# Filler matmuls on the TensorEngine in the prologue, the pipeline fill and drain rounds, and the head of the attention/FFN kernel

A Trainium2 kernel in raw Bass, reviewed for correctness before it was run.

## The reference

~~~python
import numpy as np
import jax
import jax.numpy as jnp
def _softmax(x, axis=-1):
    return jax.nn.softmax(x, axis=axis)
def _gelu(x):
    return jax.nn.gelu(x, approximate=True)
def _silu(x):
    return jax.nn.silu(x)
def _sigmoid(x):
    return jax.nn.sigmoid(x)
def _layernorm(x, axis=-1, eps=1e-05):
    m = jnp.mean(x, axis=axis, keepdims=True)
    v = jnp.var(x, axis=axis, keepdims=True)
    return (x - m) / jnp.sqrt(v + eps)
def _scatter_add(tgt, idx, src, axis=0):
    return tgt.at[idx].add(src)
def _segment_sum(src, seg, n):
    return jax.ops.segment_sum(src, seg, n)
kernel_name = 'mk_adj_ffn_d2_adj_r2_054f98'
def setup_inputs(seed: int=0):
    np.random.seed(seed)
    _w = jnp.asarray
    def _rec_inputs():
        import jax
        import jax.numpy as jnp
        _gk = jax.random.key(seed)
        x = 7.22e-05 + 1 * jax.random.normal(jax.random.fold_in(_gk, 1), (64, 128, 128), jnp.float32)
        _a = jax.random.bernoulli(jax.random.fold_in(_gk, 2), 0.125, (64, 128, 128))
        _a = jnp.logical_or(_a, jnp.swapaxes(_a, -1, -2))
        _a = jnp.logical_or(_a, jnp.eye(128, dtype=bool))
        adj = _a.astype(jnp.int32)
        return (x, adj)
    x, adj = _rec_inputs()
    def _L0_gnn_setup():
        import jax, jax.numpy as jnp
        import numpy as np
        NEG_INF = -1000000000.0
        LEAKY_ALPHA = 0.2
        key = jax.random.key(seed)
        k1, k2, k3, k4 = jax.random.split(key, 4)
        B, N, Din, Dout = (16, 1024, 128, 128)
        h = jax.random.normal(k1, (B, N, Din), dtype=jnp.float32)
        adj = jax.random.randint(k2, (B, N, N), 0, 2, dtype=jnp.int32)
        W = jax.random.normal(k3, (Din, Dout), dtype=jnp.float32) * (1.0 / np.sqrt(Din))
        a = jax.random.normal(k4, (2 * Dout,), dtype=jnp.float32) * (1.0 / np.sqrt(2 * Dout))
        return {'h': h, 'adj': adj, 'W': W, 'a': a}
    _L0_gnn_all = _L0_gnn_setup()
    _L0_gnn_in = {k: v for k, v in _L0_gnn_all.items() if k in ('W', 'a')}
    del _L0_gnn_all
    def _L0_ffn_setup():
        import jax, jax.numpy as jnp
        import numpy as np
        E, D, H, TOP_K = (6, 128, 128, 2)
        ROUTER_H = D // 2
        key = jax.random.key(seed)
        ks = jax.random.split(key, 12)
        s = 1.0 / np.sqrt(D)
        sh = 1.0 / np.sqrt(H)
        sr = 1.0 / np.sqrt(ROUTER_H)
        return {'features': jax.random.normal(ks[0], (8, 2048, D), dtype=jnp.float32), 'router_w1': jax.random.uniform(ks[1], (D, ROUTER_H), jnp.float32, -s, s), 'router_b1': jnp.zeros((ROUTER_H,), jnp.float32), 'router_w2': jax.random.uniform(ks[2], (ROUTER_H, E), jnp.float32, -sr, sr), 'router_b2': jnp.zeros((E,), jnp.float32), 'expert_w1': jax.random.uniform(ks[3], (E, D, H), jnp.float32, -s, s), 'expert_b1': jnp.zeros((E, H), jnp.float32), 'expert_w2': jax.random.uniform(ks[4], (E, H, H), jnp.float32, -sh, sh), 'expert_b2': jnp.zeros((E, H), jnp.float32), 'expert_w3': jax.random.uniform(ks[5], (E, H, D), jnp.float32, -sh, sh), 'expert_b3': jnp.zeros((E, D), jnp.float32)}
    _L0_ffn_all = _L0_ffn_setup()
    _L0_ffn_in = {k: v for k, v in _L0_ffn_all.items() if k in ('router_w1', 'router_b1', 'router_w2', 'router_b2', 'expert_w1', 'expert_b1', 'expert_w2', 'expert_b2', 'expert_w3', 'expert_b3')}
    del _L0_ffn_all
    def _L1_gnn_setup():
        import jax, jax.numpy as jnp
        import numpy as np
        NEG_BIG = -9000000000000000.0
        key = jax.random.key(seed)
        k1, k2, k3, k4 = jax.random.split(key, 4)
        B, N, FIN, FOUT = (8, 1024, 128, 128)
        inp = jax.random.normal(k1, (B, N, FIN), dtype=jnp.float32)
        adj = jax.random.randint(k2, (B, N, N), 0, 2, dtype=jnp.int32)
        W = jax.random.normal(k3, (FIN, FOUT), dtype=jnp.float32) * (1.414 / np.sqrt(FIN))
        a = jax.random.normal(k4, (2 * FOUT, 1), dtype=jnp.float32) * 0.1
        return {'input': inp, 'adj': adj, 'W': W, 'a': a}
    _L1_gnn_all = _L1_gnn_setup()
    _L1_gnn_in = {k: v for k, v in _L1_gnn_all.items() if k in ('W', 'a')}
    del _L1_gnn_all
    def _L1_ffn_setup():
        import math
        import jax, jax.numpy as jnp
        import numpy as np
        CAPACITY_FACTOR = 1.25
        TOP_K = 2
        LN_EPS = 1e-05
        def _layer_norm(x, gamma, beta):
            mu = jnp.mean(x, axis=-1, keepdims=True)
            var = jnp.var(x, axis=-1, keepdims=True)
            return (x - mu) * jax.lax.rsqrt(var + LN_EPS) * gamma + beta
        key = jax.random.key(seed)
        ks = jax.random.split(key, 4)
        B, S, D, F, E = (8, 2048, 128, 256, 8)
        x = jax.random.normal(ks[0], (B, S, D), dtype=jnp.float32)
        Wr = jax.random.normal(ks[1], (D, E), dtype=jnp.float32) / np.sqrt(D)
        br = jnp.zeros((E,), jnp.float32)
        W1 = jax.random.normal(ks[2], (E, D, F), dtype=jnp.float32) / np.sqrt(D)
        b1 = jnp.zeros((E, F), jnp.float32)
        W2 = jax.random.normal(ks[3], (E, F, D), dtype=jnp.float32) / np.sqrt(F)
        b2 = jnp.zeros((E, D), jnp.float32)
        gamma = jnp.ones((D,), jnp.float32)
        beta = jnp.zeros((D,), jnp.float32)
        return {'x': x, 'Wr': Wr, 'br': br, 'W1': W1, 'b1': b1, 'W2': W2, 'b2': b2, 'gamma': gamma, 'beta': beta}
    _L1_ffn_all = _L1_ffn_setup()
    _L1_ffn_in = {k: v for k, v in _L1_ffn_all.items() if k in ('Wr', 'br', 'W1', 'b1', 'W2', 'b2', 'gamma', 'beta')}
    del _L1_ffn_all
    return {'x': x, 'adj': adj, 'L0_gnn_W': _L0_gnn_in['W'], 'L0_gnn_a': _L0_gnn_in['a'], 'L0_ffn_router_w1': _L0_ffn_in['router_w1'], 'L0_ffn_router_b1': _L0_ffn_in['router_b1'], 'L0_ffn_router_w2': _L0_ffn_in['router_w2'], 'L0_ffn_router_b2': _L0_ffn_in['router_b2'], 'L0_ffn_expert_w1': _L0_ffn_in['expert_w1'], 'L0_ffn_expert_b1': _L0_ffn_in['expert_b1'], 'L0_ffn_expert_w2': _L0_ffn_in['expert_w2'], 'L0_ffn_expert_b2': _L0_ffn_in['expert_b2'], 'L0_ffn_expert_w3': _L0_ffn_in['expert_w3'], 'L0_ffn_expert_b3': _L0_ffn_in['expert_b3'], 'L1_gnn_W': _L1_gnn_in['W'], 'L1_gnn_a': _L1_gnn_in['a'], 'L1_ffn_Wr': _L1_ffn_in['Wr'], 'L1_ffn_br': _L1_ffn_in['br'], 'L1_ffn_W1': _L1_ffn_in['W1'], 'L1_ffn_b1': _L1_ffn_in['b1'], 'L1_ffn_W2': _L1_ffn_in['W2'], 'L1_ffn_b2': _L1_ffn_in['b2'], 'L1_ffn_gamma': _L1_ffn_in['gamma'], 'L1_ffn_beta': _L1_ffn_in['beta']}
def reference(x, adj, L0_gnn_W, L0_gnn_a, L0_ffn_router_w1, L0_ffn_router_b1, L0_ffn_router_w2, L0_ffn_router_b2, L0_ffn_expert_w1, L0_ffn_expert_b1, L0_ffn_expert_w2, L0_ffn_expert_b2, L0_ffn_expert_w3, L0_ffn_expert_b3, L1_gnn_W, L1_gnn_a, L1_ffn_Wr, L1_ffn_br, L1_ffn_W1, L1_ffn_b1, L1_ffn_W2, L1_ffn_b2, L1_ffn_gamma, L1_ffn_beta):
    import jax
    import jax.numpy as jnp
    def _L0_gnn_ref(h, adj, W, a):
        import jax, jax.numpy as jnp
        import numpy as np
        NEG_INF = -1000000000.0
        LEAKY_ALPHA = 0.2
        Wh = jnp.einsum('bnd,de->bne', h, W)
        Dout = Wh.shape[-1]
        a1, a2 = (a[:Dout], a[Dout:])
        f_i = Wh @ a1
        f_j = Wh @ a2
        e = f_i[:, :, None] + f_j[:, None, :]
        e = jax.nn.leaky_relu(e, negative_slope=LEAKY_ALPHA)
        e = jnp.where(adj > 0, e, NEG_INF)
        alpha = jax.nn.softmax(e, axis=-1)
        out = jnp.einsum('bij,bjd->bid', alpha, Wh)
        return jax.nn.elu(out)
    def _L0_ffn_ref(features, router_w1, router_b1, router_w2, router_b2, expert_w1, expert_b1, expert_w2, expert_b2, expert_w3, expert_b3):
        import jax, jax.numpy as jnp
        import numpy as np
        E, D, H, TOP_K = (6, 128, 128, 2)
        ROUTER_H = D // 2
        rh = jax.nn.relu(features @ router_w1 + router_b1)
        expert_logits = jax.nn.softmax(rh @ router_w2 + router_b2, axis=-1)
        top_w, top_i = jax.lax.top_k(expert_logits, TOP_K)
        routing_weights = jax.nn.softmax(top_w, axis=-1)
        h1 = jax.nn.relu(jnp.einsum('bsd,edh->bseh', features, expert_w1) + expert_b1)
        h2 = jax.nn.relu(jnp.einsum('bseh,ehf->bsef', h1, expert_w2) + expert_b2)
        expert_out = jnp.einsum('bsef,efo->bseo', h2, expert_w3) + expert_b3
        sel = jnp.take_along_axis(expert_out, top_i[:, :, :, None], axis=2)
        combined = jnp.sum(sel * routing_weights[..., None], axis=2)
        return combined
    def _L1_gnn_ref(input, adj, W, a):
        import jax, jax.numpy as jnp
        import numpy as np
        NEG_BIG = -9000000000000000.0
        alpha = 0.2
        h = jnp.matmul(input, W)
        F = h.shape[-1]
        a1, a2 = (a[:F, 0], a[F:, 0])
        s1 = jnp.einsum('bnf,f->bn', h, a1)
        s2 = jnp.einsum('bnf,f->bn', h, a2)
        e = s1[:, :, None] + s2[:, None, :]
        e = jax.nn.leaky_relu(e, negative_slope=alpha)
        e = jnp.where(adj > 0, e, NEG_BIG)
        attention = jax.nn.softmax(e, axis=2)
        h_prime = jnp.matmul(attention, h)
        return jax.nn.elu(h_prime)
    def _L1_ffn_ref(x, Wr, br, W1, b1, W2, b2, gamma, beta):
        import math
        import jax, jax.numpy as jnp
        import numpy as np
        CAPACITY_FACTOR = 1.25
        TOP_K = 2
        LN_EPS = 1e-05
        def _layer_norm(x, gamma, beta):
            mu = jnp.mean(x, axis=-1, keepdims=True)
            var = jnp.var(x, axis=-1, keepdims=True)
            return (x - mu) * jax.lax.rsqrt(var + LN_EPS) * gamma + beta
        B, S, D = x.shape
        E = Wr.shape[1]
        N = B * S
        K = TOP_K
        logits = jnp.mean(x, axis=1) @ Wr + br
        routing_weights = jax.nn.softmax(logits, axis=-1)
        capacity = float(math.ceil(N * CAPACITY_FACTOR / E))
        expected_loads = routing_weights.sum(axis=0) * (N / B)
        scale = jnp.where(expected_loads > capacity, capacity / expected_loads, 1.0)
        routing_weights = jax.nn.softmax(routing_weights * scale, axis=-1)
        rw_tok = jnp.broadcast_to(routing_weights[:, None, :], (B, S, E)).reshape(N, E)
        top_w, top_i = jax.lax.top_k(rw_tok, K)
        top_w = jax.nn.softmax(top_w, axis=-1)
        xf = x.reshape(N, D)
        h = jax.nn.gelu(jnp.einsum('nd,edf->enf', xf, W1) + b1[:, None, :], approximate=False)
        y = jnp.einsum('enf,efd->end', h, W2) + b2[:, None, :]
        w_dense = jnp.zeros((N, E), x.dtype).at[jnp.arange(N)[:, None], top_i].add(top_w)
        out = jnp.einsum('ne,end->nd', w_dense, y).reshape(B, S, D)
        out = _layer_norm(out + x, gamma, beta)
        return out
    x = x + _L0_gnn_ref(_layernorm(x, axis=-1), adj, L0_gnn_W, L0_gnn_a)
    x = x + _L0_ffn_ref(_layernorm(x, axis=-1), L0_ffn_router_w1, L0_ffn_router_b1, L0_ffn_router_w2, L0_ffn_router_b2, L0_ffn_expert_w1, L0_ffn_expert_b1, L0_ffn_expert_w2, L0_ffn_expert_b2, L0_ffn_expert_w3, L0_ffn_expert_b3)
    x = x + _L1_gnn_ref(_layernorm(x, axis=-1), adj, L1_gnn_W, L1_gnn_a)
    x = x + _L1_ffn_ref(_layernorm(x, axis=-1), L1_ffn_Wr, L1_ffn_br, L1_ffn_W1, L1_ffn_b1, L1_ffn_W2, L1_ffn_b2, L1_ffn_gamma, L1_ffn_beta)
    return x
_drawn_inputs = setup_inputs
def setup_inputs(seed=0):
    import zlib
    import numpy as np
    out = dict(_drawn_inputs(seed))
    spreads = {'L0_ffn_router_b1': (0.0, 0.1),
     'L0_ffn_router_b2': (0.0, 0.1),
     'L0_ffn_expert_b1': (0.0, 0.1),
     'L0_ffn_expert_b2': (0.0, 0.1),
     'L0_ffn_expert_b3': (0.0, 0.1),
     'L1_ffn_br': (0.0, 0.1),
     'L1_ffn_b1': (0.0, 0.371),
     'L1_ffn_b2': (0.0, 0.1),
     'L1_ffn_gamma': (1.0, 0.2),
     'L1_ffn_beta': (0.0, 0.1)}
    factors = {}
    for name, (base, spread) in spreads.items():
        noise = np.random.default_rng([zlib.crc32(name.encode()), seed]).standard_normal(out[name].shape)
        drawn = base * np.exp(spread * noise) if base else spread * noise
        out[name] = jnp.asarray(drawn.astype(out[name].dtype))
    for name, factor in factors.items():
        out[name] = (out[name] * factor).astype(out[name].dtype)
    return out
~~~

## The kernel before

This version passed the check below.

Parts that the change does not touch are left out, as marked.

~~~python
import concourse.bass as bass
from concourse import mybir
F32 = mybir.dt.float32
F32R = mybir.dt.float32r
BF16 = mybir.dt.bfloat16
I32 = mybir.dt.int32
U32 = mybir.dt.uint32
ALU = mybir.AluOpType
ACT = mybir.ActivationFunctionType
AX = mybir.AxisListType.X
P = 128
NG = 64
GG = 4
N = NG // GG
GW = GG * P
E0 = 6
RH = 64
E1 = 8
FF = 256
FC = FF // P
SLOPE = 0.2
EPS = 1e-5
MASKED = -5.0e9
LIFT = 2.0 ** 120
JUST_BELOW = -1e-30
CAPACITY = float(-(-NG * P * 5 // (4 * E1)))
SLOTS = 6
ROUTE = 14
SLOT = 2 * GG
STRIDE = 172
WIDE = P + 2
KW = GG * E0
KB = 64 + KW
LEAD = {"norm0": 3, "attn0": 2, "route": 1, "experts": 0, "attn1": -1, "pool": -2}
# ... lines 35 to 45 left out
def norm_stage(nc, name):
    st = {}
    st["stats"] = nc.alloc_sbuf_tensor(name + "_stats", [P, GG, 6], F32)
    st["turn"] = nc.alloc_sbuf_tensor(name + "_turn", [P, 1], F32)
    st["mv"] = nc.alloc_sbuf_tensor(name + "_mean_var", [P, GG, 2], F32)
    st["vare"] = nc.alloc_sbuf_tensor(name + "_var_eps", [P, GG], F32)
    st["rstd"] = nc.alloc_sbuf_tensor(name + "_rstd", [P, GG], F32)
    st["stats_ready"] = nc.alloc_semaphore(name + "_stats_ready")
    st["var_ready"] = nc.alloc_semaphore(name + "_var_ready")
    st["vare_ready"] = nc.alloc_semaphore(name + "_vare_ready")
    st["shift"] = nc.alloc_sbuf_tensor(name + "_shift", [P, GG], F32)
    st["shift0"] = nc.alloc_sbuf_tensor(name + "_shift0", [P, GG], F32)
    st["rstd_ready"] = nc.alloc_semaphore(name + "_rstd_ready")
    st["shift_step"] = nc.alloc_semaphore(name + "_shift_step")
    st["xn_ready"] = nc.alloc_semaphore(name + "_xn_ready")
    st["scaled"] = nc.alloc_semaphore(name + "_scaled")
# ... lines 62 to 96 left out
def attn_stage(nc, name, bank, parts):
    st = {}
    def sb(what, cols=GW, dt=F32):
        return nc.alloc_sbuf_tensor(name + "_" + what, [P, cols], dt)
    def sem(what):
        return nc.alloc_semaphore(name + "_" + what)
# ... lines 103 to 111 left out
    st["wh"] = nc.alloc_sbuf_tensor(name + "_wh", [P, GG, P + 4], F32)
    st["src"] = sb("src", P, BF16)
    st["rest"] = nc.alloc_sbuf_tensor(name + "_rest", [P, GG, 2], F32)
# ... lines 115 to 153 left out
def attn_pe_project(st, pe, g):
# ... lines 155 to 158 left out
    last.then_inc(st["wh_done"], 1)
def attn_pe_rows(st, pe, identb, g):
    pe.wait_ge(st["split_step"], 4 * g + 4)
    pe.transpose(st["bank"].bitcast(BF16)[:, 0:P], st["src"][:, :], identb[:, :]).then_inc(st["rows_done"], 1)
def attn_pe_scores(st, pe, identb, mask, spread, g):
    pe.wait_ge(st["rows_ready"], g + 1)
    pe.matmul(st["bank"][:, :], identb[:, :], mask[:, cols(g)], start=True, stop=False, skip_group_check=True)
# ... lines 166 to 183 left out
def attn_act_xT(st, a, g):
    a.wait_ge(st["xT_done"], g + 1)
    need(a, st["wh_done"], g)
    a.activation(st["xT"][:, :], st["bank"][:, :], ACT.Copy).then_inc(st["xT_ready"], 1)
def attn_act_rows(st, a, g):
    a.wait_ge(st["rows_done"], g + 1)
    need(a, st["z_done"], g)
    a.activation(st["rows"][:, :], st["bank"].bitcast(BF16)[:, 0:P], ACT.Copy).then_inc(st["rows_ready"], 1)
def attn_act_z(st, a, g):
    a.wait_ge(st["z_done"], g + 1)
    need(a, st["elu_ready"], g)
    a.activation(st["lk"][:, :], st["bank"][:, :], ACT.Copy).then_inc(st["z_ready"], 1)
def attn_act_exp(st, a, g):
    a.wait_ge(st["lk_ready"], g + 1)
# ... lines 198 to 203 left out
def attn_act_prT(st, a, g):
    a.wait_ge(st["prT_done"], g + 1)
    need(a, st["x_ready"], g)
    a.activation(st["prT"][:, :], st["bank"][:, :], ACT.Copy).then_inc(st["prT_ready"], 1)
def attn_act_elu(st, a, g):
    a.wait_ge(st["y_ready"], g + 1)
# ... lines 210 to 220 left out
def attn_dve_max(st, v, g):
# ... lines 222 to 225 left out
    need(v, st["pr_ready"], g)
    v.tensor_reduce(st["nm"][:, :], tiles(st["lk"][:, :]), AX, ALU.max, negate=True).then_inc(st["nm_ready"], 1)
def attn_dve_y(st, v, g):
    v.wait_ge(st["agg_done"], g + 1)
# ... lines 230 to 237 left out
def attn_pool_split(st, p, zero, g):
# ... lines 239 to 246 left out
    p.tensor_tensor(part_of(st, 2), st["rest"][:, :, :], part_of(st, 1), ALU.subtract).then_inc(st["split_step"], 1)
def attn_pool_residual(st, p, x, src, const_ready, g):
    settle(p, const_ready)
    p.wait_ge(st["elu_ready"], g + 1)
    p.tensor_tensor(x[:, cols(g)], src, st["prT"][:, :], ALU.add).then_inc(st["x_ready"], 1)
def build(nc, A, out):
    def sb(name, shape, dt=F32):
        return nc.alloc_sbuf_tensor(name, shape, dt)
    def sem(name):
        return nc.alloc_semaphore(name)
    bank = [nc.alloc_psum_tensor("bank%d" % b, [P, GW], F32)[:, :] for b in range(4)]
    wide = nc.alloc_psum_tensor("wide", [P, 4 * GW], F32)
# ... lines 259 to 278 left out
    centre = sb("centre", [P, P])
    spread = sb("spread", [P, 2, GG, P], BF16)
    zero = sb("zero", [P, GG, 2])
    at0 = attn_stage(nc, "at0", b_at0, at0_parts)
# ... lines 283 to 349 left out
    w_dram = nc.dram_tensor("w_scratch", (2, E0, GW), F32).ap()
    br_dram = nc.dram_tensor("br_scratch", (3, E1 * P), BF16).ap()
    hid = [at0["lk"], at0["pr"], p_xn, w2[:, 0:GG, :].rearrange("p a d -> p (a d)")]
    up_bank = [bank[0], bank[1], bank[4], bank[5]]
    down_bank = [[bank[2], bank[3]], [bank[6], bank[7]]]
    res = [at0["xT"], at0["prT"]]
    xb = [at1["xT"], at0["y"]]
# ... lines 357 to 370 left out
    wc_ready = sem("wc_ready")
    spread_step = sem("spread_step")
    level_ready = sem("level_ready")
    b3_zero = sem("b3_zero")
# ... lines 375 to 423 left out
    EARLY = 16 * 6
    SMALL = 16 * 19
    LATE = 16 * 9
    def rounds(eng, body):
# ... lines 428 to 432 left out
        for i in range(N - 3, N + 2):
            body(i, i)
    def chosen(engine, first, count):
        return nc.values_load_multi_w_load_instructions(
            gidx[0:1, bass.ds(first * 2, 2 * count)], engines=(engine,), min_val=0, max_val=E1 - 1,
            skip_runtime_bounds_check_because="clamped to these bounds where gidx is written")[1]
    def live(stage, i0, shift=0):
        return 0 <= i0 + LEAD[stage] + shift < N
    def last(i0):
        return i0 == N - 1 - LEAD["pool"]
    def newest(i, i0, stage):
        lead = LEAD[stage] + 1
        if isinstance(i, int):
            return max(0, min(i + lead, N))
        return i + lead
    with nc.Block() as block:
        @block.sync
        def _(sp):
# ... lines 451 to 465 left out
            def load(g, par):
                settle(sp, const_ready)
                need(sp, x_loaded, 16 * g)
                sp.dma_start(tiles(x[:, cols(g)]), xg[g] if isinstance(g, int) else
                             xg[bass.ds(g, 1)].rearrange("a p t d -> p (a t) d")).then_inc(x_loaded, 16)
                settle(sp, const_ready)
                need(sp, xin_loaded, 16 * g)
                need(sp, at0["xT_done"], g - 1)
                sp.dma_start(tiles(xin[:, par, :]), xg[g] if isinstance(g, int) else
                             xg[bass.ds(g, 1)].rearrange("a p t d -> p (a t) d")).then_inc(xin_loaded, 16)
                settle(sp, const_ready)
                need(sp, adj_loaded, 16 * g)
                need(sp, mask_ready, g - 1)
                sp.dma_start(tiles(adj_in[:, par, :]), ag[g] if isinstance(g, int) else
                             ag[bass.ds(g, 1)].rearrange("a p t d -> p (a t) d")).then_inc(adj_loaded, 16)
            sp.dma_start(at0["w"][:, 0:P], A["L0_gnn_W"]).then_inc(early_loaded, 16)
            sp.dma_start(at1["w"][:, 0:P], A["L1_gnn_W"]).then_inc(early_loaded, 16)
            def weights(g, par):
                settle(sp, const_ready)
                need(sp, h2w_ready, (g - 1) * E0 + 1)
                settle(sp, const_ready)
                sp.wait_ge(wrow_ready, g + 1)
                sp.dma_start(w_dram[par].rearrange("e (t p) -> (e t) p", p=P), wrow[0:KW, :]).then_inc(w_stored, 16)
                settle(sp, const_ready)
                sp.wait_ge(w_stored, 16 * g + 16)
                for e in range(E0):
                    if e > 0:
                        settle(sp, const_ready)
                        need(sp, h2w_ready, (g - 1) * E0 + e + 1)
                    sp.dma_start(wide_w[:, e, :], w_dram[par, e].partition_broadcast(P)).then_inc(w_loaded[e], 16)
# ... lines 496 to 502 left out
            def body(i, i0):
                if i0 >= 2 - LEAD["norm0"] and live("norm0", i0):
                    load(i + 3, (i0 + 1) % 2)
                if live("route", i0):
# ... lines 507 to 528 left out
        def _(p):
            p.memset(b3[:, :], 0.0).then_inc(b3_zero, 1)
            p.memset(ident[:, :], 0.0).then_inc(const_step, 1)
            p.memset(identb[:, :], 0.0).then_inc(const_step, 1)
            p.memset(centre[:, :], -1.0 / P).then_inc(const_step, 1)
            p.wait_ge(const_step, 3)
            for m in (ident, identb):
                p.affine_select(out=m[:, :], in_=m[:, :], compare_op=ALU.not_equal, fill=1.0, base=0,
                                pattern=[[-1, P]], channel_multiplier=1).then_inc(const_ready, 1)
            p.affine_select(out=centre[:, :], in_=centre[:, :], compare_op=ALU.not_equal, fill=1.0 - 1.0 / P, base=0,
                            pattern=[[-1, P]], channel_multiplier=1).then_inc(const_ready, 1)
            p.memset(minus_half[:, :], -0.5).then_inc(const_ready, 1)
            p.memset(eps[:, :], EPS).then_inc(const_ready, 1)
            p.memset(minus_one[:, :], -1.0).then_inc(const_ready, 1)
            p.memset(ones[:, :], 1.0).then_inc(const_ready, 1)
            p.memset(zero[:, :, :], 0.0)
            p.memset(at0["wh"][:, :, 0:1], 1.0).then_inc(ones_ready, 1)
            p.memset(at1["wh"][:, :, 0:1], 1.0).then_inc(ones_ready, 1)
            p.memset(at0["src"][:, :], 0.0).then_inc(spread_step, 1)
            p.memset(at1["src"][:, :], 0.0).then_inc(spread_step, 1)
            p.memset(spread[:, :, :, :], 0.0).then_inc(spread_step, 1)
            for q in range(3):
                p.wait_ge(spread_step, 3 + q)
                p.affine_select(out=spread[:, :, :, :].rearrange("p w t d -> p (w t) d"),
                                in_=spread[:, :, :, :].rearrange("p w t d -> p (w t) d"),
                                compare_op=ALU.not_equal, fill=1.0, base=-q,
                                pattern=[[-16, 2 * GG], [0, P]], channel_multiplier=1).then_inc(spread_step, 1)
            def later_constants():
                p.memset(level[:, :, :], JUST_BELOW).then_inc(const_step, 1)
# ... lines 558 to 568 left out
            def body(i, i0):
                if live("attn0", i0):
                    attn_pool_split(at0, p, zero, i + 2)
                if live("attn1", i0):
# ... lines 573 to 575 left out
                if live("attn1", i0, -1) and not last(i0):
                    attn_pool_residual(at1, p, x, xe[:, i0 % 2, :], const_ready, i - 2)
                if live("attn1", i0) and i0 != N:
                    attn_pool_split(at1, p, zero, i - 1)
# ... lines 580 to 588 left out
                if live("route", i0, 1):
                    norm_root(rn, p, eps, minus_half, i + 2, rn["xn_ready"])
                if i0 == -LEAD["norm0"]:
                    later_constants()
                if i0 == N:
# ... lines 594 to 619 left out
        def _(a):
            with nc.allow_non_contiguous_dma(reason="bias columns, once"):
# ... lines 622 to 634 left out
                a.dma_start(w3[:, :, :], A["L0_ffn_expert_w3"].rearrange("e d h -> d e h"))\
                    .then_inc(small_loaded, 16)
            a.wait_ge(const_ready, 5)
            a.activation(at0["nm"][:, :], eps[:, :], ACT.Copy)
            def relu2(n, e):
# ... lines 640 to 642 left out
            def relu1(n, e):
                a.wait_ge(l1_done, n + 1)
                a.activation(h1[:, e % 2, :], b_h1[:, :], ACT.Relu, bias=b1[:, e:e + 1]).then_inc(h1_ready, 1)
            def x_tile(g):
                return lambda t: x[:, bass.ds(g * GW + t * P, P)]
            def buf_tile(buf):
                return lambda t: buf[:, t * P:(t + 1) * P]
            def pooled(g):
                a.wait_ge(p_xnT_done, g + 1)
                for t in range(GG):
                    m = bass.ds(g * GG + t, 1)
                    last = a.activation(xnT3[:, bass.ds(g * GW + t * P, P)], b_pool[:, t * P:(t + 1) * P],
                                        ACT.Copy, accum_out=msum[:, m])
                last.then_inc(xnT3_ready, 1)
            def body(i, i0):
                run = live("experts", i0)
                if i0 == -LEAD["route"]:
                    a.wait_ge(small_loaded, SMALL)
                    a.wait_ge(split_step, 5)
                attn0, attn1, route, pool = (live(k, i0) for k in ("attn0", "attn1", "route", "pool"))
                n = i * E0
                if live("attn1", i0, -1):
                    attn_act_prT(at1, a, i - 2)
                if run:
                    relu2(n, 0)
                    relu1(n + 1, 1)
                if attn0:
                    attn_act_rows(at0, a, i + 2)
                if route:
# ... lines 672 to 677 left out
                if live("attn1", i0, -1):
                    attn_act_elu(at1, a, i - 2)
                if attn0:
                    attn_act_z(at0, a, i + 2)
                if run:
# ... lines 683 to 692 left out
                if run:
                    relu1(n + 3, 3)
                if attn0:
                    attn_act_exp(at0, a, i + 2)
                if route:
                    a.wait_ge(route_step, ROUTE * (i + 1) + 2)
                    a.activation(pe0[:, :, :], lgd[:, :, :], ACT.Exp).then_inc(pe0_ready, 1)
                if run:
                    relu2(n + 3, 3)
                if attn0:
                    attn_act_prT(at0, a, i + 2)
                if run:
# ... lines 705 to 713 left out
                if run:
                    relu2(n + 4, 4)
                if attn0:
                    attn_act_elu(at0, a, i + 2)
                if run:
# ... lines 719 to 721 left out
                if pool and i0 < N:
                    pooled(i - 2)
                if live("attn0", i0, 1):
                    attn_act_xT(at0, a, i + 3)
                if run:
# ... lines 727 to 754 left out
            def store(g, par):
                settle(a, const_ready)
                a.wait_ge(fin_ready, g + 1)
                dst = outg[g] if isinstance(g, int) else outg[bass.ds(g, 1)].rearrange("a p t d -> p (a t) d")
                a.dma_start(dst, tiles(fin[par][:, :])).then_inc(stored[par], 16)
            def group(g, g0, par):
# ... lines 761 to 779 left out
        def _(v):
            for j, at in enumerate((at0, at1)):
                v.wait_ge(wT_done, j + 1)
                v.tensor_copy(at["wT"][:, :], at["bank"][:, 0:P]).then_inc(wT_ready, 1)
            for j, at in enumerate((at0, at1)):
                v.wait_ge(wa_done, 2)
                v.tensor_copy(at["w"][:, P:WIDE], b_misc[:, 2 * j:2 * j + 2]).then_inc(wa_ready, 1)
            for j, at in enumerate((at0, at1)):
                v.wait_ge(wc_done, j + 1)
                v.tensor_copy(at["wc"][:, :], at["bank"][:, 0:WIDE]).then_inc(wc_ready, 1)
            def split_w1():
                v.wait_ge(early_loaded, EARLY)
# ... lines 792 to 898 left out
            def measure(st, g, source_ready, value, src=None):
                settle(v, const_ready)
                v.wait_ge(source_ready, value)
                need(v, st["var_ready"], g)
                norm_measure(st, v, src or x_tile(g), g, st["xn_ready"] if st in (rn, pn) else st["rstd_ready"])
            def body(i, i0):
                run = live("experts", i0)
                n = i * E0
                attn0, attn1, route, pool = (live(k, i0) for k in ("attn0", "attn1", "route", "pool"))
                if attn0:
                    attn_dve_wh(at0, v, i + 2)
                if route:
                    need(v, r_xnT_done, i + 1)
                    norm_apply(rn, v, buf_tile(r_xn), x_tile(i + 1), i + 1)
                if i0 == -LEAD["route"]:
                    split_b3()
                if live("route", i0, -1):
# ... lines 916 to 935 left out
                if live("attn1", i0, -1):
                    attn_dve_elu(at1, v, i - 2)
                    if last(i0):
                        v.wait_ge(at1["elu_ready"], N)
                        v.tensor_tensor(x[:, cols(N - 1)], xe[:, i0 % 2, :], at1["prT"][:, :], ALU.add)\
                            .then_inc(at1["x_ready"], 1)
                if attn0:
                    attn_dve_max(at0, v, i + 2)
                if live("norm0", i0):
# ... lines 945 to 951 left out
                if pool:
# ... lines 953 to 955 left out
                    if i0 >= N:
                        v.wait_ge(p_xnT_done, i - 2)
                        norm_apply(pn, v, buf_tile(p_xn), x_tile(i - 2), i - 2)
                if i0 == -LEAD["norm0"]:
                    split_w1()
                if route:
                    route_first(i + 1)
                if route:
                    route_rank(i + 1)
                if attn0:
                    attn_dve_y(at0, v, i + 2)
                if run:
                    weigh(n + 3, i, 3)
                if route:
                    route_weights(i + 1)
                if i0 == -LEAD["route"]:
                    weight_rows(i + 1)
                if attn0:
                    attn_dve_elu(at0, v, i + 2)
                    settle(v, const_ready)
                    v.wait_ge(at0["elu_ready"], i + 3)
                    v.tensor_tensor(x[:, cols(i + 2)], x[:, cols(i + 2)], at0["prT"][:, :], ALU.add)\
# ... lines 978 to 982 left out
                if live("route", i0, 1):
                    measure(rn, i + 2, at0["x_ready"], i + 3)
                if route and i0 != -LEAD["route"]:
                    weight_rows(i + 1)
                if run:
# ... lines 988 to 990 left out
            rounds(v, body)
            count = [0]
            def step(ins):
                count[0] += 1
                ins.then_inc(head_dve, 1)
                v.wait_ge(head_dve, count[0])
            def h(j, w=E1):
                return hd[:, j, 0:w]
            def minus_max(src, j):
                step(v.tensor_reduce(h(j, 1), src, AX, ALU.max, negate=True))
            def softmax_end(e, dst, j, nth):
                v.wait_ge(head_act, nth)
# ... lines 1003 to 1033 left out
            def tail_sum(g, par):
# ... lines 1035 to 1037 left out
                need(v, fin_ready, g - 1)
                for t in range(GG):
                    s = slice(t * P, (t + 1) * P)
                    last = v.scalar_tensor_tensor(sm[par][:, s], down_bank[par][t // 2][:, (t % 2) * 2 * P:(t % 2) * 2 * P + P],
                                                  gw[:, bass.ds(GG * g + t, 1)], res[par][:, s], ALU.mult, ALU.add)
                last.then_inc(mixed, 1)
                v.wait_ge(mixed, g + 1)
                for t in range(GG):
                    s = slice(t * P, (t + 1) * P)
                    last = v.scalar_tensor_tensor(sm[par][:, s], down_bank[par][t // 2][:, (t % 2) * 2 * P + P:(t % 2) * 2 * P + 2 * P],
                                                  gw[:, bass.ds(GG * g + t + NG, 1)], sm[par][:, s], ALU.mult, ALU.add)
                last.then_inc(sum_ready, 1)
                settle(v, const_ready)
                v.wait_ge(sum_ready, g + 1)
                norm_measure(fn, v, buf_tile(sm[par]), g, fn["xn_ready"])
            def residual(g, par):
                settle(v, const_ready)
                need(v, sum_ready, g - 1)
                for q in range(GG):
                    m = bass.ds(g * GG + q, 1)
                    last = v.tensor_scalar(res[par][:, q * P:(q + 1) * P], x_tile(g)(q), rstd3[:, m], shift3[:, m],
                                           ALU.mult, ALU.add)
                last.then_inc(res_normed, 1)
            def finish(g, par):
                v.wait_ge(scaled_ready, g + 1)
                v.wait_ge(xb_ready, g + 1)
                need(v, stored[par], 8 * (g - par))
                v.tensor_tensor(fin[par][:, :], sm[par][:, :], xb[par][:, :], ALU.add).then_inc(fin_ready, 1)
            def group(g, g0, par):
                residual(g, par)
                if g0 > 0:
                    tail_sum(g - 1, 1 - par)
                if g0 > 1:
                    finish(g - 2, par)
            for g in range(4):
                group(g, g, g % 2)
            with v.Fori(4, N - 1, 2) as g:
                group(g, 4, 0)
                group(g + 1, 5, 1)
            tail_sum(N - 1, 1)
            finish(N - 2, 0)
            norm_apply(fn, v, buf_tile(sm[1]), buf_tile(sm[1]), N - 1)
            finish(N - 1, 1)
        @block.tensor
        def _(pe):
            pe.wait_ge(early_loaded, EARLY)
            pe.wait_ge(const_ready, 3)
            for at in (at0, at1):
                pe.transpose(at["bank"][:, 0:P], at["w"][:, 0:P], ident[:, :]).then_inc(wT_done, 1)
            pe.wait_ge(wT_ready, 2)
            for j, at in enumerate((at0, at1)):
                pe.matmul(b_misc[:, 2 * j:2 * j + 2], at["wT"][:, :], at["a"][:, :], start=True, stop=True)\
                    .then_inc(wa_done, 1)
            pe.wait_ge(wa_ready, 2)
            for at in (at0, at1):
                pe.matmul(at["bank"][:, 0:WIDE], centre[:, :], at["w"][:, :], start=True, stop=True).then_inc(wc_done, 1)
            pe.wait_ge(wc_ready, 2)
            pe.wait_ge(const_ready, 7)
            def layer1(n, g, par, e):
                ws = slice(e * P, (e + 1) * P)
                pe.matmul(b_h1[:, :], w1h[:, ws], xnTh[:, par, :], start=True, stop=False)
                pe.matmul(b_h1[:, :], w1l[:, ws], xnTh[:, par, :], start=False, stop=False)
                pe.matmul(b_h1[:, :], w1h[:, ws], xnTl[:, par, :], start=False, stop=True)\
                    .then_inc(l1_done, 1)
            def layer2(n, e):
                pe.wait_ge(h1_ready, n + 1)
                need(pe, h2_ready, n)
                pe.matmul(b_h2[:, :], w2[:, e, :], h1[:, e % 2, :], start=True, stop=True).then_inc(l2_done, 1)
            def bias3(g):
                pe.wait_ge(wrow_low, g + 1)
                need(pe, x_experts_ready, g)
                pe.matmul(b_out[:, :], wrows[:, :], b3x[:, :, :].rearrange("p t d -> p (t d)"), start=True, stop=False,
                          skip_group_check=True)
            def layer3(n, e):
                pe.wait_ge(h2w_ready, n + 1)
                for t in range(GG):
                    s = slice(t * P, (t + 1) * P)
                    last = pe.matmul(b_out[:, s], h2w[:, e % 2, s], w3[:, e, :], start=False,
                                     stop=(e == E0 - 1), skip_group_check=True)
                last.then_inc(l3_done, 1)
            def weights_transpose(g):
                pe.wait_ge(route_step, ROUTE * (g + 1))
                pe.transpose(b_misc[0:KB, 0:P], wgt[:, :, :].rearrange("p r c -> p (r c)")[:, 0:KB], ident[:, :])\
                    .then_inc(wrow_done, 1)
            def route_transpose(i, i0):
                pe.wait_ge(rn["xn_ready"], i + 2)
                need(pe, wrow_ready, i + 1)
                for t in range(GG):
                    q = slice(t * P, (t + 1) * P)
                    last = pe.transpose(b_misc[:, q], r_xn[:, q], ident[:, :])
                last.then_inc(r_xnT_done, 1)
            def route_hidden(g, par):
                pe.wait_ge(xnTh_ready, g + 1)
                pe.wait_ge(xnTl_ready, g + 1)
                pe.matmul(b_misc[0:RH, :], rw1h[:, :], xnTh[:, par, :], start=True, stop=False)
                pe.matmul(b_misc[0:RH, :], rw1l[:, :], xnTh[:, par, :], start=False, stop=False)
                pe.matmul(b_misc[0:RH, :], rw1h[:, :], xnTl[:, par, :], start=False, stop=True)\
                    .then_inc(rh_done, 1)
            def route_logits(g):
                pe.wait_ge(rh_ready, g + 1)
                for t in range(GG):
                    last = pe.matmul(b_misc[:, t * E0:(t + 1) * E0], rh[:, t * P:(t + 1) * P], rw2[:, :],
                                     start=True, stop=True)
                last.then_inc(lg_done, 1)
            def pool_transpose(i, i0):
                g = i - 2
                pe.wait_ge(pn["xn_ready"], g + 1)
                need(pe, xnT3_ready, g)
                for t in range(GG):
                    q = slice(t * P, (t + 1) * P)
                    last = pe.transpose(b_pool[:, q], p_xn[:, q], ident[:, :])
                last.then_inc(p_xnT_done, 1)
            def body(i, i0):
                run = live("experts", i0)
                attn0, attn1, route, pool = (live(k, i0) for k in ("attn0", "attn1", "route", "pool"))
                par = i0 % 2
                n = i * E0
                if i0 == -LEAD["attn0"]:
                    pe.wait_ge(spread_step, 6)
                    pe.wait_ge(ones_ready, 2)
                if i0 == -LEAD["route"]:
                    pe.wait_ge(small_loaded, SMALL)
                    pe.wait_ge(split_step, 5)
                if i0 == 0:
                    pe.wait_ge(split_step, 12)
                if run:
                    layer2(n, 0)
                if live("attn1", i0, -1):
                    need(pe, at0["wh_ready"], newest(i, i0, "attn0"))
                    attn_pe_aggregate(at1, pe, i - 2)
                if live("experts", i0, -1):
                    layer3(n - 1, E0 - 1)
                if run:
                    layer1(n + 1, i, par, 1)
                if attn0:
                    attn_pe_rows(at0, pe, identb, i + 2)
                if route:
                    route_transpose(i, i0)
                if run:
                    layer2(n + 1, 1)
                if attn0:
                    pe.wait_ge(mask_ready, i + 3)
                    attn_pe_scores(at0, pe, identb, mask, spread, i + 2)
                if run:
                    layer1(n + 2, i, par, 2)
                    bias3(i)
                if attn1:
                    attn_pe_transpose_x(at1, pe, ident, xe[:, (i0 + 1) % 2, :], i - 1, x_experts_ready, i)
                if run:
                    layer3(n, 0)
                if route:
                    route_hidden(i + 1, 1 - par)
                if run:
                    layer2(n + 2, 2)
                    layer1(n + 3, i, par, 3)
                if attn1:
                    need(pe, at1["y_ready"], newest(i - 1, i0 - 1, "attn1"))
                    attn_pe_project(at1, pe, i - 1)
                if run:
                    layer3(n + 1, 1)
                if route:
                    route_logits(i + 1)
                if attn0:
                    attn_pe_transpose_probs(at0, pe, ident, i + 2)
                if run:
                    layer2(n + 3, 3)
                    layer1(n + 4, i, par, 4)
                if attn1:
                    attn_pe_rows(at1, pe, identb, i - 1)
                if run:
                    layer3(n + 2, 2)
                if attn0:
                    need(pe, at1["wh_ready"], newest(i, i0, "attn1"))
                    attn_pe_aggregate(at0, pe, i + 2)
                if run:
                    layer2(n + 4, 4)
                    layer1(n + 5, i, par, 5)
                if attn1:
                    attn_pe_scores(at1, pe, identb, mask, spread, i - 1)
                if run:
                    layer3(n + 3, 3)
                if pool:
                    pool_transpose(i, i0)
                if live("attn0", i0, 1):
                    attn_pe_transpose_x(at0, pe, ident, xin[:, (i0 + 1) % 2, :], i + 3, xin_loaded, 16 * (i + 3) + 16)
                if route:
                    weights_transpose(i + 1)
                if run:
                    layer2(n + 5, 5)
                if live("experts", i0, 1):
                    pe.wait_ge(xnTl_ready, i + 2)
                    layer1(n + 6, i + 1, 1 - par, 0)
                if run:
                    layer3(n + 4, 4)
                if live("attn0", i0, 1):
                    need(pe, at0["y_ready"], newest(i, i0, "attn0"))
                    attn_pe_project(at0, pe, i + 3)
                if attn1:
                    attn_pe_transpose_probs(at1, pe, ident, i - 1)
            rounds(pe, body)
            pe.wait_ge(late_loaded, LATE)
            pe.wait_ge(xnT3_ready, N)
            pe.matmul(b_misc[0:NG, 0:E1], msum[:, :], wr[:, :], start=True, stop=True).then_inc(head_pe, 1)
            pe.wait_ge(head_dve, 5)
            pe.matmul(b_misc[0:NG, 0:E1], ones[0:NG, 0:NG], hd[:, 4, :], start=True, stop=True)\
                .then_inc(head_pe, 1)
            pe.wait_ge(head_diag, 2)
            pe.matmul(b_misc[:, 0:2 * NG], ones[0:NG, :], diag[:, 2:4, :].rearrange("p a b -> p (a b)"),
                      start=True, stop=True).then_inc(head_pe, 1)
            pe.wait_ge(head_diag, 4)
            pe.matmul(b_at1[:, 0:2 * NG], ones[0:NG, :], diag[:, 0:2, :].rearrange("p a b -> p (a b)"),
                      start=True, stop=True).then_inc(head_pe, 1)
            pe.wait_ge(gidx_ready, 1)
            pe.wait_ge(brow_zero, 2)
            pe.wait_ge(brow_loaded, 16)
            def up(m, slot, g_even):
                t = slot % GG
                need(pe, gelu_ready, m - 3)
                pe.wait_ge(w1_loaded[slot], 16 * g_even + 32)
                for j in range(2 * FC):
                    k, c = j // FC, j % FC
                    last = pe.matmul(up_bank[t][:, j * P:(j + 1) * P], w1c[:, slot, k, c * P:(c + 1) * P],
                                     xnT3[:, bass.ds(m * P, P)], start=True, stop=True, skip_group_check=True)
                last.then_inc(up_done, 1)
            def down(m, gpar, t, experts):
                pe.wait_ge(gelu_ready, m + 1)
                for k in range(2):
                    at = (2 * (t % 2) + k) * P
                    pe.matmul(down_bank[gpar][t // 2][:, at:at + P], onesb[:, :],
                              b2row[:, bass.ds(experts[k], 1), :].rearrange("p a d -> p (a d)"),
                              start=True, stop=False, skip_group_check=True)
                    for c in range(FC):
                        j = FC * k + c
                        last = pe.matmul(down_bank[gpar][t // 2][:, at:at + P], hid[t][:, j * P:(j + 1) * P],
                                         W2[:, bass.ds(experts[k], 1), c * P:(c + 1) * P].rearrange("p a d -> p (a d)"),
                                         start=False, stop=(c == FC - 1), skip_group_check=True)
                last.then_inc(down_done, 1)
            def group(g, g0, gpar):
                g_even = g - gpar
                early = 2 if g0 > 0 else 0
                picked = chosen(mybir.EngineType.PE, GG * g - early, 2 + early)
                pairs_of = [picked[2 * q:2 * q + 2] for q in range(2 + early)]
                for t in range(GG):
                    up(GG * g + t, GG * gpar + t, g_even)
                    if t < 2 and g0 > 0:
                        down(GG * g + t - 2, 1 - gpar, t + 2, pairs_of[t])
                    if t == 2:
                        need(pe, sum_ready, g - 1)
                    if t == 2 and g0 == 0:
                        pe.wait_ge(gw_ready, 1)
                    if t >= 2:
                        down(GG * g + t - 2, gpar, t - 2, pairs_of[t - 2 + early])
            for g in range(4):
                group(g, g, g % 2)
            with pe.Fori(4, N - 1, 2) as g:
# ... lines 1293 to 1297 left out
_INS = ["x", "adj", "L0_gnn_W", "L0_gnn_a", "L0_ffn_router_w1", "L0_ffn_router_b1", "L0_ffn_router_w2",
# ... lines 1299 to 1301 left out
def kernel(**inputs):
# ... lines 1303 to 1307 left out
    for name in _INS:
        a = _np.ascontiguousarray(inputs[name])
        arrays["in_" + name] = a
        args[name] = nc.dram_tensor("in_" + name, a.shape, mybir.dt.from_np(a.dtype), kind="ExternalInput").ap()
    out = nc.dram_tensor("out_0", (NG, P, P), F32, kind="ExternalOutput").ap()
# ... lines 1313 to 1316 left out
~~~

## The change

The change keeps the PE array busy while it would otherwise wait, so that its clock gate stays open at the full rate. Discarded bf16 matmuls of `identb` against `identb` or a slice of `spread` are issued before the first weights arrive, in the fill rounds (`i0 < 0`), in the drain rounds (`i0 >= N`) and between the small matmuls of the head. The fill work writes `b_pool`, which the pool stage does not use yet. The drain and head work writes `b_h1`, which the experts no longer use.

~~~diff
--- before.py
+++ after.py
@@ -1079,10 +1079,22 @@
             norm_apply(fn, v, buf_tile(sm[1]), buf_tile(sm[1]), N - 1)
             finish(N - 1, 1)
         @block.tensor
         def _(pe):
+            def busy(bank, count):
+                for _ in range(count):
+                    pe.matmul(bank[:, 0:2 * P], identb[:, :], spread[:, 0, 0:2, :].rearrange("p t d -> p (t d)"),
+                              start=True, stop=True, skip_group_check=True)
+            def busy_fill(i0, count):
+                if i0 < 0:
+                    busy(b_pool, count)
+            def busy_drain(i0, count):
+                if i0 >= N:
+                    busy(b_h1, count)
+            pe.wait_ge(const_ready, 3)
+            for _ in range(24):
+                pe.matmul(b_pool[:, 0:P], identb[:, :], identb[:, :], start=True, stop=True, skip_group_check=True)
             pe.wait_ge(early_loaded, EARLY)
-            pe.wait_ge(const_ready, 3)
             for at in (at0, at1):
                 pe.transpose(at["bank"][:, 0:P], at["w"][:, 0:P], ident[:, :]).then_inc(wT_done, 1)
             pe.wait_ge(wT_ready, 2)
             for j, at in enumerate((at0, at1)):
@@ -1162,16 +1174,21 @@
                     pe.wait_ge(split_step, 12)
                 if run:
                     layer2(n, 0)
                 if live("attn1", i0, -1):
+                    busy_drain(i0, 3)
                     need(pe, at0["wh_ready"], newest(i, i0, "attn0"))
                     attn_pe_aggregate(at1, pe, i - 2)
                 if live("experts", i0, -1):
                     layer3(n - 1, E0 - 1)
                 if run:
                     layer1(n + 1, i, par, 1)
                 if attn0:
+                    if i0 == -LEAD["attn0"]:
+                        pe.wait_ge(spread_step, 6)
+                    busy_fill(i0, 12)
                     attn_pe_rows(at0, pe, identb, i + 2)
+                    busy_fill(i0, 3)
                 if route:
                     route_transpose(i, i0)
                 if run:
                     layer2(n + 1, 1)
@@ -1181,30 +1198,38 @@
                 if run:
                     layer1(n + 2, i, par, 2)
                     bias3(i)
                 if attn1:
+                    busy_drain(i0, 3)
                     attn_pe_transpose_x(at1, pe, ident, xe[:, (i0 + 1) % 2, :], i - 1, x_experts_ready, i)
                 if run:
                     layer3(n, 0)
                 if route:
+                    busy_fill(i0, 6)
                     route_hidden(i + 1, 1 - par)
+                    busy_fill(i0, 4)
                 if run:
                     layer2(n + 2, 2)
                     layer1(n + 3, i, par, 3)
                 if attn1:
                     need(pe, at1["y_ready"], newest(i - 1, i0 - 1, "attn1"))
+                    busy_drain(i0, 3)
                     attn_pe_project(at1, pe, i - 1)
                 if run:
                     layer3(n + 1, 1)
                 if route:
                     route_logits(i + 1)
                 if attn0:
+                    busy_fill(i0, 16 if i0 == -LEAD["attn0"] else 0)
                     attn_pe_transpose_probs(at0, pe, ident, i + 2)
+                    busy_fill(i0, 3)
                 if run:
                     layer2(n + 3, 3)
                     layer1(n + 4, i, par, 4)
                 if attn1:
+                    busy_drain(i0, 10)
                     attn_pe_rows(at1, pe, identb, i - 1)
+                    busy_drain(i0, 2)
                 if run:
                     layer3(n + 2, 2)
                 if attn0:
                     need(pe, at1["wh_ready"], newest(i, i0, "attn1"))
@@ -1216,11 +1241,15 @@
                     attn_pe_scores(at1, pe, identb, mask, spread, i - 1)
                 if run:
                     layer3(n + 3, 3)
                 if pool:
+                    busy_drain(i0, 18 if i0 == N else 30)
                     pool_transpose(i, i0)
+                    busy_drain(i0, 4)
                 if live("attn0", i0, 1):
+                    busy_fill(i0, 5)
                     attn_pe_transpose_x(at0, pe, ident, xin[:, (i0 + 1) % 2, :], i + 3, xin_loaded, 16 * (i + 3) + 16)
+                    busy_fill(i0, 3)
                 if route:
                     weights_transpose(i + 1)
                 if run:
                     layer2(n + 5, 5)
@@ -1237,14 +1266,17 @@
             rounds(pe, body)
             pe.wait_ge(late_loaded, LATE)
             pe.wait_ge(xnT3_ready, N)
             pe.matmul(b_misc[0:NG, 0:E1], msum[:, :], wr[:, :], start=True, stop=True).then_inc(head_pe, 1)
+            busy(b_h1, 6)
             pe.wait_ge(head_dve, 5)
             pe.matmul(b_misc[0:NG, 0:E1], ones[0:NG, 0:NG], hd[:, 4, :], start=True, stop=True)\
                 .then_inc(head_pe, 1)
+            busy(b_h1, 14)
             pe.wait_ge(head_diag, 2)
             pe.matmul(b_misc[:, 0:2 * NG], ones[0:NG, :], diag[:, 2:4, :].rearrange("p a b -> p (a b)"),
                       start=True, stop=True).then_inc(head_pe, 1)
+            busy(b_h1, 6)
             pe.wait_ge(head_diag, 4)
             pe.matmul(b_at1[:, 0:2 * NG], ones[0:NG, :], diag[:, 0:2, :].rearrange("p a b -> p (a b)"),
                       start=True, stop=True).then_inc(head_pe, 1)
             pe.wait_ge(gidx_ready, 1)
~~~

## The check

The check is the build for the chip, then a run in the instruction-level simulator with its race detector on. The run must end, and the outputs must be finite and agree with the reference within bounds. The ways it can end:

A. it passes
B. a data race: two accesses to the same memory (SBUF, PSUM or DRAM) that nothing orders, a PSUM bank conflict among them
C. a semaphore race: a wait that different increments can meet, or an increment or clear that is not ordered with a wait and can change what the wait sees
D. deadlock or hang: instructions wait on each other for ever, whether the build finds the cycle, the simulator stops, or the run times out
E. NaN or inf turns up in an output or on the way
F. wrong values: finite, but they differ from the reference by more than the check allows
G. a read of memory that was never written or still holds another tile's data, or an access out of bounds
H. the build refuses the kernel: no space, an operand or instruction that the hardware rules do not allow, or a check of the builder such as low-precision accumulation
I. the chip stops the program with an error

## The review, before the run

The results of the filler matmuls are never read. Four things can go wrong: their operands may not be ready, their banks may still be in use, they may disturb an open accumulation group, or a moved wait may block.

**Operands, prologue.** The 24 opening matmuls read only `identb`. `pe.wait_ge(const_ready, 3)` now stands before them. Pool's first three `const_ready` increments are the `affine_select`s of `ident`, `identb` and `centre`, so `identb` is complete. The moved wait depends on Pool alone and cannot block.

**Operands, fill rounds.** `busy` also reads `spread[:, 0, 0:2, :]`. Pool writes `spread` with one memset and three `affine_select`s. With the two `src` memsets these take `spread_step` to 6. PE waits for 6 in two places, the old one at the top of `body` and the new one before `busy_fill(i0, 12)`. Both are guarded by `i0 == -LEAD["attn0"]`, which is i0 = -2.

The rounds start earlier, at -3, since `LEAD["norm0"]` is 3 and `later_constants` and `split_w1` run at `i0 == -LEAD["norm0"]`. On PE at i0 = -3:
- `live("attn0", -3, 1)` tests 0 <= -3 + 2 + 1 = 0 < 16, which is true. That branch must run there, because it transposes group 0.
- The branch now begins with `busy_fill(i0, 5)`. As -3 < 0, five matmuls read `spread`, and three more follow the transpose.
- `attn0`, `route`, `attn1`, `pool` and `experts` are all dead, so no other wait in the body comes first.

Before this point PE has waited on `const_ready` 3 and 7, `early_loaded`, `wT_ready`, `wa_ready` and `wc_ready`. The seventh `const_ready` is `p.memset(ones...)`, which stands before the `spread` memset in Pool's program. The other three semaphores come from VectorE copies that wait only on PE. The visible `early_loaded` loads are issued by SP, and no Pool DMA is visible ahead of the `spread` writes. So nothing orders Pool's writes of `spread` before these PE reads. The Trainium skill's "Trainium Architecture — The Big Picture" says that engines run independently and are ordered only by semaphores.

In time, the `spread` memset is probably finished by then, while the three 1024-column selects may still be running. An unordered access is therefore likelier than a never-written read. The value is discarded, so the output would not change.

**Bank `b_pool`.** `pool_transpose` is its only other visible PE writer and `pooled` its visible reader. The pool stage is first live at i0 = 2, after the last fill round (-1). Safe, provided its allocation, which is not shown, gives it a bank of its own. It uses all 512 columns, which suggests that it does.

**Bank `b_h1`.** Its visible reader is `relu1` on ScalarE. The last `layer2(95, 5)` at i0 = 15 waits for `h1_ready` >= 96, so every read has finished before the first `busy_drain` at i0 = 16. `layer1(n + 6, ...)` is off at i0 = 15. Safe.

**Accumulation bits.** Per the skill's PSUM page, a starting matmul clears the bits of its whole bank on the quadrants it writes. No open group sits in `b_h1` or `b_pool` when filler runs. `b_out`'s long group is in a bank of its own.

**Head.** `busy(b_h1, ...)` writes a bank that no visible head step uses. `head_pe` gains no increment, so the counts hold. Later `up` and `down` writes follow in PE order.

**Same-engine overwrites.** Successive filler matmuls overwrite one region in program order on PE, as the accumulating ones already do.

**Shapes and dtypes.** bf16 [128,128] against bf16 [128,256] into 256 fp32 columns fits half a bank. The slice of `spread` is contiguous.

**Semaphores and hangs.** Filler carries no increment. The only added wait repeats one already met. No cycle arises.

**Least trust:** `busy_fill(i0, 5)` in the `live("attn0", i0, 1)` branch, one round before the `spread_step` wait.

Chances: A 9%, B 82%, C 1%, D 1%, E 2%, F 1%, G 3%, H 1%, I 0%.

Forecast: B

## The result

The version failed with a data race.

~~~text
RaceCondition: Single-core race (core 0)
READ(spread) without proper synchronization with prior op WRITE(spread) which is Pool instruction #25, but this READ is only synchronized with Pool instructions through #16.
Prior Instruction I-728 :  PL TensorScalarAffineSelect out=[dt.bfloat16@spread_set:[[1024, 128], [1, 1024]]] in=[R[Pool_val_1065353216_729], dt.bfloat16@spread_set:[[1024, 128], [1, 1024]]] base=-2 pattern=[[-16, 8], [0, 128]] channel_multiplier=1 compare_op=AluOpType.not_equal fill_value=nan  update:S[spread_step]++1
Current Instruction I-5315 :  PE Matmult wait:S[const_ready]>=7 out=[dt.float32@bank3_set:[[512, 128], [1, 256]]] in=[dt.bfloat16@spread_set:[[1024, 128], [1, 256]], dt.bfloat16@identb_set:[[128, 128], [1, 128]]] start_tensor_calc=True stop_tensor_calc=True tile_size=(128, 128) tile_position=(0, 0) 
~~~

## The repair

A later version passed the same check. Against the failing version:

~~~diff
--- before.py
+++ after.py
@@ -1079,19 +1079,19 @@
             norm_apply(fn, v, buf_tile(sm[1]), buf_tile(sm[1]), N - 1)
             finish(N - 1, 1)
         @block.tensor
         def _(pe):
             def busy(bank, count):
                 for _ in range(count):
                     pe.matmul(bank[:, 0:2 * P], identb[:, :], spread[:, 0, 0:2, :].rearrange("p t d -> p (t d)"),
                               start=True, stop=True, skip_group_check=True)
             def busy_fill(i0, count):
-                if i0 < 0:
+                if -LEAD["attn0"] <= i0 < 0:
                     busy(b_pool, count)
             def busy_drain(i0, count):
                 if i0 >= N:
                     busy(b_h1, count)
             pe.wait_ge(const_ready, 3)
             for _ in range(24):
                 pe.matmul(b_pool[:, 0:P], identb[:, :], identb[:, :], start=True, stop=True, skip_group_check=True)
             pe.wait_ge(early_loaded, EARLY)
             for at in (at0, at1):
~~~

## Why

The filler reads `spread` one round before PE has waited for it. `busy` passes `spread[:, 0, 0:2, :]` as the moving operand, and `busy_fill` is guarded only by `if i0 < 0:`. The waits `pe.wait_ge(spread_step, 6)`, both the old one at the top of `body` and the one the change adds, stand under `if i0 == -LEAD["attn0"]`, which is i0 = -2.

The first round with work for PE is i0 = -3. There `live("attn0", i0, 1)` tests 0 <= -3 + 2 + 1 < 16 and is true, because group 0 must be transposed. The other branches are dead: `attn0` gives -1, `route` -2, `experts` -3, `attn1` -4 and `pool` -5. So the first PE instruction of the round is the first matmul of `busy_fill(i0, 5)`, and no wait in the body precedes it.

The message agrees. The offending matmul carries `wait:S[const_ready]>=7`, which matches `pe.wait_ge(const_ready, 7)`, the last wait before `rounds(pe, body)` in the visible text. Its operands are `spread_set` with 256 columns and `identb_set`. Its output is 256 columns of `bank3_set`, which fits `b_pool[:, 0:2 * P]` if `b_pool` is that bank; its definition is left out.

The seventh `const_ready` increment comes from `p.memset(ones[:, :], 1.0)`. After it, Pool's program issues `zero`, the two `wh` memsets, the two `src` memsets, the `spread` memset and three `affine_select`s. The last of these is the ninth instruction after the `ones` memset, if neither the waits nor any register loads between them are numbered. The message gives Pool #16 as the last instruction PE is ordered after and #25 as the conflicting write, a distance of nine. The write has `base=-2`, which is q = 2, the third select. PE was therefore ordered after the `ones` memset and after none of the writes of `spread`.

The repair is one line: `if -LEAD["attn0"] <= i0 < 0:`. It drops the filler of round -3, five matmuls before the transpose of group 0 and three after it. From i0 = -2 on, every filler follows the `spread_step` wait at the top of `body`. The value 6 is reached only when all three selects have finished, since the two `src` memsets, the `spread` memset and the three selects give one increment each. This is a cure and does not merely silence the check: the unordered reads are gone, and those that remain have a real semaphore edge. The price is that PE gets no filler in that round.

Several parts of the change have nothing to do with the fault:
- The 24 opening matmuls read only `identb`, which `const_ready` >= 3 covers.
- The `busy_drain` calls and the filler in the head read `spread` long after the wait.
- The wait added before `busy_fill(i0, 12)` repeats one already met in the same round.

All of these stand unchanged in the version that passed. Placing `pe.wait_ge(spread_step, 6)` before `rounds(pe, body)` should also order the reads, but would make PE wait for the selects earlier. That is not run.

The evidence does not settle whether the selects were in fact still running when the matmul read `spread`, since the detector reports missing order. It also does not show whether the filler gained any time.

## On a chip

The missing order is real on a chip as well, and a filler matmul could read `spread` while Pool is still writing it. By the visible code the output should not change: the product goes to `b_pool`, nothing reads it, and `pool_transpose` writes all four column blocks before `pooled` reads them after `p_xnT_done`. This rests on the code and on the skill's SBUF page, which gives PE its own read ports and names no error for such overlap; no chip run is shown.

## The review in hindsight

The review was right in both the letter and the place. The deciding step was to evaluate the guard at the earliest round instead of the round where the wait was added: "`live("attn0", -3, 1)` tests 0 <= -3 + 2 + 1 = 0 < 16, which is true." It then listed every semaphore PE had waited on by then. It saw that the furthest of them into Pool's program, the seventh `const_ready`, comes from the `ones` memset, "which stands before the `spread` memset in Pool's program". The tool's #16 against #25 is that same gap.

It also kept the missing order apart from the harmless result ("The value is discarded, so the output would not change"), which led to B over E, F or G. Its remark that the selects may still be running is a guess about timing that the message neither confirms nor refutes. The letter did not depend on it.

## What to carry to other kernels

A dummy instruction whose result is discarded still reads its operands, and each read must be ordered after the operand's last writer. When such work goes into a software pipeline's prologue, evaluate its guard at the earliest round in which its branch is live, and compare that round with the one in which the wait stands. A count reached on one semaphore says nothing about what the producing engine issues after the increment that reached it, such as constants set up later.
